# A change to a kernel

A Trainium2 kernel in Tile for eight cores. Each change is traced through the code before it is run; then its result is given, and at the end why.

## The reference

~~~python
import numpy as np
import jax
import jax.numpy as jnp
def _softmax(x, axis=-1):
    return jax.nn.softmax(x, axis=axis)
def _gelu(x):
    return jax.nn.gelu(x, approximate=True)
def _silu(x):
    return jax.nn.silu(x)
def _sigmoid(x):
    return jax.nn.sigmoid(x)
def _layernorm(x, axis=-1, eps=1e-05):
    m = jnp.mean(x, axis=axis, keepdims=True)
    v = jnp.var(x, axis=axis, keepdims=True)
    return (x - m) / jnp.sqrt(v + eps)
def _scatter_add(tgt, idx, src, axis=0):
    return tgt.at[idx].add(src)
def _segment_sum(src, seg, n):
    return jax.ops.segment_sum(src, seg, n)
kernel_name = 'mk_seq_preln_d1_jaxref_r8_932339'
def setup_float32(seed: int=0):
    np.random.seed(seed)
    _w = jnp.asarray
    def _L0_attn_setup():
        import jax, jax.numpy as jnp
        import numpy as np
        B, N, D_IN, D_OUT = (4, 256, 128, 128)
        key = jax.random.key(0)
        k = jax.random.split(key, 6)
        x = jax.random.normal(k[0], (B, N, D_IN), dtype=jnp.float32)
        sc_in = 1.0 / np.sqrt(D_IN)
        sc_out = 1.0 / np.sqrt(D_OUT)
        W_spin = jax.random.uniform(k[1], (D_OUT, D_IN), jnp.float32, -sc_in, sc_in)
        b_spin = jax.random.uniform(k[2], (D_OUT,), jnp.float32, -sc_in, sc_in)
        W_global = jax.random.uniform(k[3], (D_OUT, D_OUT), jnp.float32, -sc_out, sc_out)
        W_J = jax.random.uniform(k[4], (D_OUT, D_OUT), jnp.float32, -sc_out, sc_out)
        beta = jnp.ones((1,), dtype=jnp.float32)
        return {'x': x, 'W_spin': W_spin, 'b_spin': b_spin, 'W_global': W_global, 'W_J': W_J, 'beta': beta}
    _L0_attn_in = _L0_attn_setup()
    def _L0_ffn_setup():
        import jax, jax.numpy as jnp
        import numpy as np
        E, K, D, H = (8, 2, 128, 256)
        B, S = (1, 128)
        def _grouped_swiglu(x_sorted, counts, w1, w2, w3):
            if hasattr(jax.lax, 'ragged_dot'):
                gs = counts.astype(jnp.int32)
                h = jax.nn.silu(jax.lax.ragged_dot(x_sorted, w1, gs)) * jax.lax.ragged_dot(x_sorted, w3, gs)
                return jax.lax.ragged_dot(h, w2, gs)
            pos = jnp.arange(x_sorted.shape[0])
            eid = jnp.searchsorted(jnp.cumsum(counts), pos, side='right')
            out = jnp.zeros((x_sorted.shape[0], w2.shape[-1]), x_sorted.dtype)
            for e in range(w1.shape[0]):
                xm = jnp.where((eid == e)[:, None], x_sorted, 0.0)
                he = jax.nn.silu(xm @ w1[e]) * (xm @ w3[e])
                out = out + he @ w2[e]
            return out
        key = jax.random.key(0)
        k0, k1, k2, k3, k4 = jax.random.split(key, 5)
        sD = 1.0 / np.sqrt(D)
        sH = 1.0 / np.sqrt(H)
        return {'hidden_states': jax.random.normal(k0, (B, S, D), jnp.float32), 'gate_w': jax.random.normal(k1, (E, D), jnp.float32) * sD, 'w1': jax.random.normal(k2, (E, D, H), jnp.float32) * sD, 'w2': jax.random.normal(k3, (E, H, D), jnp.float32) * sH, 'w3': jax.random.normal(k4, (E, D, H), jnp.float32) * sD}
    _L0_ffn_in = _L0_ffn_setup()
    _d = {'L0_attn_x': _L0_attn_in['x'], 'L0_attn_W_spin': _L0_attn_in['W_spin'], 'L0_attn_b_spin': _L0_attn_in['b_spin'], 'L0_attn_W_global': _L0_attn_in['W_global'], 'L0_attn_W_J': _L0_attn_in['W_J'], 'L0_attn_beta': _L0_attn_in['beta'], 'L0_ffn_gate_w': _L0_ffn_in['gate_w'], 'L0_ffn_w1': _L0_ffn_in['w1'], 'L0_ffn_w2': _L0_ffn_in['w2'], 'L0_ffn_w3': _L0_ffn_in['w3']}
    _x0 = _d['L0_attn_x']
    _d['L0_attn_x'] = jax.random.normal(jax.random.fold_in(jax.random.key(0), 1), (2, 1024, 128), dtype=_x0.dtype)
    del _x0
    return _d
def reference_float32(L0_attn_x, L0_attn_W_spin, L0_attn_b_spin, L0_attn_W_global, L0_attn_W_J, L0_attn_beta, L0_ffn_gate_w, L0_ffn_w1, L0_ffn_w2, L0_ffn_w3):
    def _L0_attn_ref(x, W_spin, b_spin, W_global, W_J, beta):
        import jax, jax.numpy as jnp
        import numpy as np
        B, N, D_IN, D_OUT = (4, 256, 128, 128)
        s = jnp.einsum('bni,oi->bno', x, W_spin) + b_spin
        mean_field = jnp.mean(s, axis=1, keepdims=True)
        global_influence = jnp.einsum('bmd,od->bmo', mean_field, W_global)
        energy_fields = jnp.einsum('bnd,od->bno', s, W_J)
        scale = 1.0 / jnp.sqrt(jnp.float32(s.shape[2]))
        scores = jnp.einsum('bnd,bmd->bnm', energy_fields, s) * scale
        affinities = jax.nn.softmax(scores, axis=-1)
        local_field = jnp.einsum('bnm,bmd->bnd', affinities, s)
        return jnp.tanh(beta * (s + global_influence + local_field))
    def _L0_ffn_ref(hidden_states, gate_w, w1, w2, w3):
        import jax, jax.numpy as jnp
        import numpy as np
        E, K, D, H = (8, 2, 128, 256)
        B, S = (1, 128)
        def _grouped_swiglu(x_sorted, counts, w1, w2, w3):
            if hasattr(jax.lax, 'ragged_dot'):
                gs = counts.astype(jnp.int32)
                h = jax.nn.silu(jax.lax.ragged_dot(x_sorted, w1, gs)) * jax.lax.ragged_dot(x_sorted, w3, gs)
                return jax.lax.ragged_dot(h, w2, gs)
            pos = jnp.arange(x_sorted.shape[0])
            eid = jnp.searchsorted(jnp.cumsum(counts), pos, side='right')
            out = jnp.zeros((x_sorted.shape[0], w2.shape[-1]), x_sorted.dtype)
            for e in range(w1.shape[0]):
                xm = jnp.where((eid == e)[:, None], x_sorted, 0.0)
                he = jax.nn.silu(xm @ w1[e]) * (xm @ w3[e])
                out = out + he @ w2[e]
            return out
        x = hidden_states.reshape(-1, D)
        N = x.shape[0]
        scores = jax.nn.softmax(x @ gate_w.T, axis=-1)
        top_scores, sel = jax.lax.top_k(scores, K)
        sel_flat = sel.T.reshape(-1)
        scores_flat = top_scores.T.reshape(-1)
        order = jnp.argsort(sel_flat, stable=True)
        tok_sorted = order % N
        scores_sorted = scores_flat[order]
        counts = jnp.bincount(sel_flat, length=E)
        x_sorted = x[tok_sorted]
        y = _grouped_swiglu(x_sorted, counts, w1, w2, w3)
        weighted = y * scores_sorted[:, None]
        out = jnp.zeros((N, D), x.dtype).at[tok_sorted].add(weighted)
        return out.reshape(hidden_states.shape)
    x = L0_attn_x
    x = x + _L0_attn_ref(_layernorm(x, axis=-1), L0_attn_W_spin, L0_attn_b_spin, L0_attn_W_global, L0_attn_W_J, L0_attn_beta)
    x = x + _L0_ffn_ref(_layernorm(x, axis=-1), L0_ffn_gate_w, L0_ffn_w1, L0_ffn_w2, L0_ffn_w3)
    return x
_drawn_inputs = setup_float32
def setup_float32(seed=0):
    import zlib
    import numpy as np
    out = dict(_drawn_inputs(seed))
    spreads = {}
    factors = {'L0_attn_W_J': 3.144}
    for name, (base, spread) in spreads.items():
        noise = np.random.default_rng([zlib.crc32(name.encode()), seed]).standard_normal(out[name].shape)
        drawn = base * np.exp(spread * noise) if base else spread * noise
        out[name] = jnp.asarray(drawn.astype(out[name].dtype))
    for name, factor in factors.items():
        out[name] = (out[name] * factor).astype(out[name].dtype)
    return out
def setup_inputs():
    return {k: jnp.asarray(v).astype(jnp.bfloat16) for k, v in setup_float32(0).items()}
def reference(**inputs):
    out = reference_float32(**{k: v.astype(jnp.float32) for k, v in inputs.items()})
    return jax.tree.map(lambda v: v.astype(jnp.bfloat16), out)
~~~

## The kernel

This version passes the check below.

~~~python
import math
import concourse.bass as bass
from concourse import mybir
from concourse.libnrt import PhysicalAddress, get_dma_mask_from_physical, logical_to_physical_core_id
ACT = mybir.ActivationFunctionType
ALU = mybir.AluOpType
AX = mybir.AxisListType
ET = mybir.EngineType
BF = mybir.dt.bfloat16
F32 = mybir.dt.float32
I32 = mybir.dt.int32
GROUPS = [list(range(8))]
NK, D, NQ, E, H = 1024, 128, 256, 8, 256
EPS = 1e-5
LIM = 50.0
ORDER = """
bn0 bn1 ag0 bn2 ag1 bn3 ve0 ag2 w2624:0 Tw ag3 bn4 pw0 Bmm ve1 WT bn5 Bs ag4 bn7 pw1 w384:4 Hmm nmr0 Amb ag5 n0_ n1_
Tg ve2 bn6 Hs pw2 nmr1 ag7 betaf w128:0 F0 ag6 n2_ n3_ ve3 xT0 TT pw3 nmr2 w576:1 F1 n5_ Amm n4_ GWm SG1 xT1 AT n6_ V0
GW n7_ F2 ST10 sq sk0 F3 xT2 ST00 xT3 EX10 NR MF nm V1 EX00 ST01 mf fl ST11 sk1 EX01 SG2 PV00 sg w256:3 PV01 EX11 IF
rec0 PV10 fd0 PV11 th0 rec1 rs0 fd1 b20 th1 a20 LOAD v20 rs1 p20 b21 a21 n20 v21 w3648:0 T20 p21 x2T0 w704:0 U100 n21
L0 U102 si00 mx0 T21 U103 df0 x2T1 U101 tg0 mk0 si02 L1 U112 dn0 mx1 U113 rc0 si01 df1 U110 wg0 mk1 e10 G01 tg1 si13
e20 dn1 G00 e30 rc1 U111 gs01 wg1 gm00 G10 si11 G11 gm01 e11 gm10 si10 U300 U301 hs00 gm11 U310 U311 si03 m301 m300
U303 hs11 U313 m303 U302 hs10 D01 m311 U312 m302 hs13 D00 D03 hs12 m310 D02 m313 si12 D10 o0 D11 e21 D13 m312 e31 D12
o1
""".split()
BANK = dict(
    item.split("=")
    for item in """
Bp=1 Tp=0 Hp=2 Gp=4 tp0=5 tp1=6 tp2=2 tp3=4 Ap=3 ST00=6 ST01=1 ST10=5 ST11=4 nrm=3 V0=1 V1=2 gw=7 mfp=7 sgp=0 zp0=5
xp0=7 lp0=2 gb00=1 gb01=2 h100=6 h300=2 Y=4 h101=5 h301=1 h102=1 h302=6 h103=4 h303=5 zp1=3 xp1=0 lp1=3 gb10=5 gb11=6
h110=0 h310=3 h111=3 h311=0 h112=7 h312=1 h113=6 h313=2
""".split()
)
ON = dict(
    item.split("=")
    for item in """
gm01=POOL m300=POOL m310=ACT m311=POOL m312=ACT m313=ACT mf=DVE n1=ACT n2=ACT n4=ACT sg=ACT sk1=DVE xT0=DVE xT1=DVE
xT2=DVE xT3=DVE
""".split()
)
FREE_BANKS = "0123"
def input_shard_spec():
    return {"L0_attn_x": ("core_a", None, None)}
def kernel(tc, ins, outs):
    nc = tc.nc
    PE, DVE, SC, PL, SP = nc.tensor, nc.vector, nc.scalar, nc.gpsimd, nc.sync
    ENG = {"DVE": DVE, "ACT": SC, "POOL": PL}
    x = ins["L0_attn_x"][0]
    out = outs[0]
    with (
        tc.tile_pool(name="sb", bufs=1) as cp,
        tc.tile_pool(name="ps", bufs=1, space=bass.MemoryType.PSUM) as pp,
    ):
        def sb(name, shape, dt=F32):
            return cp.tile(shape, dt, name=name)
        xr = x.rearrange("(c p t) d -> c p t d", c=4, p=128)
        xb = sb("xb", [128, 8, D], BF)
        for arm in tc.SwitchCoreId([ET.SP], n=128):
            own = arm.logical % 4
            for c in range(4):
                SP.dma_start(out=xb[:, 2 * c : 2 * c + 2, :], in_=xr[(own + c) % 4])
        W = sb("W", [128, D], BF)
        Wg = sb("Wg", [128, D], BF)
        WJ = sb("WJ", [128, D], BF)
        bcol = sb("bcol", [128, 1], BF)
        beta = sb("beta", [128, 1], BF)
        gw = sb("gw", [8, D], BF)
        w1 = sb("w1", [128, E, H], BF)
        w3 = sb("w3", [128, E, H], BF)
        w2 = sb("w2", [128, E, 2, D], BF)
        SP.dma_start(out=bcol[:], in_=ins["L0_attn_b_spin"].rearrange("(p o) -> p o", o=1))
        SP.dma_start(out=Wg[:], in_=ins["L0_attn_W_global"][:, :])
        SP.dma_start(out=gw[:], in_=ins["L0_ffn_gate_w"][:, :])
        SP.dma_start(out=beta[:], in_=ins["L0_attn_beta"].rearrange("(o p) -> o p", o=1).to_broadcast([128, 1]))
        SP.dma_start(out=w1[:], in_=ins["L0_ffn_w1"].rearrange("e d h -> d e h"))
        SP.dma_start(out=w3[:], in_=ins["L0_ffn_w3"].rearrange("e d h -> d e h"))
        SP.dma_start(out=w2[:], in_=ins["L0_ffn_w2"].rearrange("e (p c) d -> p e c d", c=2))
        ones = sb("ones", [128, 512], BF)
        ident = sb("ident", [128, 128], BF)
        nident = sb("nident", [128, 128], BF)
        ident2 = sb("ident2", [128, 128], BF)
        scratch = sb("scratch", [128, 1])
        epst = sb("epst", [128, 1])
        nhalf = sb("nhalf", [128, 2])
        ybuf = sb("ybuf", [128, 8, 2, D], BF)
        osb = sb("osb", [128, 2, D], BF)
        st, mv, ve, rstd, nmr = sb("st", [128, 8, 6]), sb("mv", [128, 8, 2]), sb("ve", [128, 8]), sb("rstd", [128, 8]), sb("nmr", [128, 8])
        xn = sb("xn", [128, 8, D], BF)
        xnT = sb("xnT", [128, NK], BF)
        sk = sb("sk", [128, 8, D + 1], BF)
        AT = sb("AT", [128, NQ], BF)
        sq = sb("sq", [128, NQ], BF)
        nmax = sb("nmax", [128, 1])
        flag = sb("flag", [128, 1], I32)
        Bs, Hs, WT = sb("Bs", [128, D], BF), sb("Hs", [128, D], BF), sb("WT", [128, D], BF)
        TT = sb("TT", [128, D + 8], BF)
        WgT, gwT = TT[:, 0:D], TT[:, D : D + 8]
        GW = sb("GW", [128, D], BF)
        betaf = sb("betaf", [128, 1])
        mx, mxb = sb("mx", [128, 2, 2]), sb("mxb", [128, 2], BF)
        PT = sb("PT", [128, 2, 8, 128], BF)
        mf = sb("mf", [128, 1], BF)
        sg = sb("sg", [128, 2, D])
        h, th, fld = sb("h", [128, 2, D]), sb("th", [128, 2, D]), sb("fld", [128, 2, D])
        rden = sb("rden", [128, 2])
        st2, mv2, ve2, rs2 = sb("st2", [128, 2, 6]), sb("mv2", [128, 2, 2]), sb("ve2", [128, 2]), sb("rs2", [128, 2])
        x2 = sb("x2", [128, 2, D], BF)
        x2T = sb("x2T", [128, 2, 128], BF)
        sl = sb("sl", [128, 2, 4, 4, 128], BF)
        hh = sb("hh", [128, 2, 4, 4, 128], BF)
        h3s = sb("h3s", [128, 2, 4, 4, 128], BF)
        top, df, tg, dn, ee, mk = (sb(n, [128, 2, 8]) for n in ("top", "df", "tg", "dn", "ee", "mk"))
        es = sb("es", [128, 2])
        wgt = sb("wgt", [128, 2, 8], BF)
        wgn = sb("wgn", [128, 2, 8])
        xg = sb("xg", [128, 2, E, 128], BF)
        gs = sb("gs", [128, 2, E, 128], BF)
        acc = sb("acc", [128, 2, D])
        live = {}
        def ps(name, shape=(128, 512), dt=F32):
            if name not in live:
                live[name] = pp.tile(list(shape), dt, tag=f"bank{BANK[name]}", name=name)
            return live[name]
        def evac(name, dst, src, scale=1.0):
            if ON.get(name, "ACT") == "ACT":
                SC.activation(out=dst, in_=src, func=ACT.Copy, scale=scale)
            elif scale == 1.0:
                DVE.tensor_copy(out=dst, in_=src)
            else:
                DVE.tensor_scalar(out=dst, in0=src, scalar1=scale, scalar2=None, op0=ALU.mult)
        stages = {}
        def stage(name):
            def put(fn):
                stages[name] = fn
                return fn
            return put
        def filler(cols, bank):
            wt = pp.tile([128, 512], F32, tag=f"bank{bank}", name="warm")
            while cols > 0:
                PE.matmul(wt[:, 0 : min(512, cols)], lhsT=ones[:, 0:128], rhs=ones[:, 0 : min(512, cols)], start=True, stop=True)
                cols -= 512
        def q4(ap):
            return ap.rearrange("p (f q) -> p f q", f=4)
        @stage("Bmm")
        def _():
            PE.matmul(ps("Bp")[:, 0:D], lhsT=WJ[:], rhs=W[:], start=True, stop=True)
        @stage("Bs")
        def _():
            evac("Bs", Bs[:], ps("Bp")[:, 0:D])
        @stage("Tw")
        def _():
            PE.transpose(ps("Tp", [128, D], BF)[:], W[:], ident[:])
        @stage("WT")
        def _():
            evac("WT", WT[:], ps("Tp")[:])
        @stage("Hmm")
        def _():
            PE.matmul(ps("Hp", [128, D])[:], lhsT=W[:], rhs=Bs[:], start=True, stop=True)
        @stage("Hs")
        def _():
            evac("Hs", Hs[:], ps("Hp")[:])
        @stage("Tg")
        def _():
            gp = ps("Gp", [128, D + 8], BF)
            PE.transpose(gp[:, 0:D], Wg[:], ident[:])
            PE.transpose(gp[:, D : D + 8], gw[:], ident[0:8, 0:8])
        @stage("TT")
        def _():
            evac("TT", TT[:], ps("Gp")[:])
        @stage("GWm")
        def _():
            PE.matmul(ps("gw", [128, D])[:], lhsT=W[:], rhs=WgT, start=True, stop=True)
        @stage("GW")
        def _():
            evac("GW", GW[:], ps("gw")[:])
        @stage("betaf")
        def _():
            SC.activation(out=betaf[:], in_=beta[:], func=ACT.Copy)
        def ln1(t):
            @stage(f"bn{t}")
            def _():
                DVE.bn_stats(out=st[:, t, :], in_=xb[:, t, :])
            @stage(f"ag{t}")
            def _():
                DVE.bn_aggr(out=mv[:, t, :], in_=st[:, t, :])
            @stage(f"n{t}_")
            def _():
                on = ON.get(f"n{t}", "DVE")
                if on == "ACT":
                    SC.activation(
                        out=xn[:, t, :], in_=xb[:, t, :], func=ACT.Identity, scale=rstd[:, t : t + 1],
                        bias=nmr[:, t : t + 1],
                    )
                else:
                    ENG[on].tensor_scalar(
                        out=xn[:, t, :], in0=xb[:, t, :], scalar1=mv[:, t, 0:1], scalar2=rstd[:, t : t + 1],
                        op0=ALU.subtract, op1=ALU.mult,
                    )
        def ln1_pair(c):
            s2 = slice(2 * c, 2 * c + 2)
            @stage(f"ve{c}")
            def _():
                DVE.tensor_scalar(out=ve[:, s2], in0=mv[:, s2, 1], scalar1=EPS, scalar2=None, op0=ALU.add)
            @stage(f"pw{c}")
            def _():
                PL.tensor_tensor(out=rstd[:, s2], in0=ve[:, s2], in1=nhalf[:], op=ALU.pow)
            @stage(f"nmr{c}")
            def _():
                DVE.scalar_tensor_tensor(
                    out=nmr[:, s2], in0=mv[:, s2, 0], scalar=-1.0, in1=rstd[:, s2], op0=ALU.mult, op1=ALU.mult
                )
            @stage(f"F{c}")
            def _():
                tp = ps(f"tp{c}", [128, 2 * D], BF)
                for i in range(2):
                    PE.transpose(tp[:, i * D : (i + 1) * D], xn[:, 2 * c + i, :], ident[:])
            @stage(f"xT{c}")
            def _():
                evac(f"xT{c}", xnT[:, c * 256 : (c + 1) * 256], ps(f"tp{c}")[:])
        for t in range(8):
            ln1(t)
        for c in range(4):
            ln1_pair(c)
        @stage("Amb")
        def _():
            PE.matmul(ps("Ap", [128, NQ])[:], lhsT=Bs[:], rhs=bcol[:].to_broadcast([128, NQ]), start=True, stop=False)
        @stage("Amm")
        def _():
            PE.matmul(ps("Ap")[:], lhsT=Hs[:], rhs=xnT[:, 0:NQ], start=False, stop=True)
        @stage("AT")
        def _():
            evac("AT", AT[:], ps("Ap")[:], scale=1.0 / math.sqrt(D))
        @stage("sq")
        def _():
            ENG[ON.get("sq", "DVE")].tensor_tensor(out=sq[:], in0=AT[:], in1=AT[:], op=ALU.mult)
        @stage("NR")
        def _():
            PE.matmul(ps("nrm", [128, NQ])[:], lhsT=ones[:, 0:128], rhs=sq[:], start=True, stop=True)
        @stage("nm")
        def _():
            DVE.tensor_reduce(out=nmax[:], in_=ps("nrm")[:], axis=AX.X, op=ALU.max)
        @stage("fl")
        def _():
            DVE.tensor_scalar(out=flag[:], in0=nmax[:], scalar1=LIM * LIM / D, scalar2=None, op0=ALU.is_gt)
        def scoresT(bank, t, b, stop):
            for i in range(4):
                kt = 4 * b + i
                PE.matmul(
                    bank[:, i * 128 : (i + 1) * 128], lhsT=xnT[:, kt * 128 : (kt + 1) * 128],
                    rhs=AT[:, t * 128 : (t + 1) * 128], start=(i == 0), stop=(stop and i == 3), skip_group_check=True,
                )
        def expo(bank, t, b):
            SC.activation(out=PT[:, t, 4 * b : 4 * b + 4, :], in_=q4(bank[:]), func=ACT.Exp)
        def pv(zp, t, b):
            for kt in range(4 * b, 4 * b + 4):
                PE.matmul(zp[:], lhsT=PT[:, t, kt, :], rhs=sk[:, kt, :], start=(kt == 0), stop=(kt == 7))
        def attention(t):
            for b in range(2):
                stages[f"ST{t}{b}"] = lambda t=t, b=b: scoresT(ps(f"ST{t}{b}"), t, b, True)
                stages[f"EX{t}{b}"] = lambda t=t, b=b: expo(ps(f"ST{t}{b}"), t, b)
                stages[f"PV{t}{b}"] = lambda t=t, b=b: pv(ps(f"zp{t}", [128, D + 1]), t, b)
            @stage(f"rec{t}")
            def _():
                DVE.reciprocal(out=rden[:, t : t + 1], in_=ps(f"zp{t}")[:, D : D + 1])
            @stage(f"fd{t}")
            def _():
                DVE.scalar_tensor_tensor(
                    out=fld[:, t, :], in0=ps(f"zp{t}")[:, 0:D], scalar=rden[:, t : t + 1], in1=sg[:, t, :],
                    op0=ALU.mult, op1=ALU.add,
                )
            @stage(f"th{t}")
            def _():
                SC.activation(out=th[:, t, :], in_=fld[:, t, :], func=ACT.Tanh, scale=betaf[:])
            @stage(f"rs{t}")
            def _():
                DVE.tensor_tensor(out=h[:, t, :], in0=th[:, t, :], in1=xb[:, t, :], op=ALU.add)
            @stage(f"b2{t}")
            def _():
                DVE.bn_stats(out=st2[:, t, :], in_=h[:, t, :])
            @stage(f"a2{t}")
            def _():
                DVE.bn_aggr(out=mv2[:, t, :], in_=st2[:, t, :])
            @stage(f"v2{t}")
            def _():
                DVE.tensor_scalar(out=ve2[:, t : t + 1], in0=mv2[:, t, 1:2], scalar1=EPS, scalar2=None, op0=ALU.add)
            @stage(f"p2{t}")
            def _():
                PL.tensor_tensor(out=rs2[:, t : t + 1], in0=ve2[:, t : t + 1], in1=nhalf[:, 0:1], op=ALU.pow)
            @stage(f"n2{t}")
            def _():
                DVE.tensor_scalar(
                    out=x2[:, t, :], in0=h[:, t, :], scalar1=mv2[:, t, 0:1], scalar2=rs2[:, t : t + 1],
                    op0=ALU.subtract, op1=ALU.mult,
                )
            @stage(f"T2{t}")
            def _():
                PE.transpose(ps(f"xp{t}", [128, 128], BF)[:], x2[:, t, :], ident[:])
            @stage(f"x2T{t}")
            def _():
                if ON.get(f"x2T{t}", "DVE") == "DVE":
                    DVE.tensor_copy(out=x2T[:, t, :], in_=ps(f"xp{t}")[:])
                else:
                    SC.activation(out=x2T[:, t, :], in_=ps(f"xp{t}")[:], func=ACT.Copy)
        for t in range(2):
            attention(t)
        def values(g):
            @stage(f"V{g}")
            def _():
                vp = ps(f"V{g}", [128, 4, D])
                for i in range(4):
                    kt = 4 * g + i
                    PE.matmul(vp[:, i, :], lhsT=xnT[:, kt * 128 : (kt + 1) * 128], rhs=WT[:], start=True, stop=True)
            stages[f"sk{g}"] = lambda: evac(f"sk{g}", sk[:, 4 * g : 4 * g + 4, 0:D], ps(f"V{g}")[:])
        for g in range(2):
            values(g)
        @stage("MF")
        def _():
            mp = ps("mfp", [128, 1])
            for kt in range(8):
                PE.matmul(mp[:], lhsT=xn[:, kt, :], rhs=ones[:, 0:1], start=(kt == 0), stop=(kt == 7))
        @stage("mf")
        def _():
            evac("mf", mf[:], ps("mfp")[:], scale=1.0 / NK)
        @stage("SG1")
        def _():
            sp = ps("sgp", [128, 2, D])
            for t in range(2):
                PE.matmul(
                    sp[:, t, :], lhsT=xnT[:, t * 128 : (t + 1) * 128], rhs=WT[:], start=(t == 0), stop=False,
                    skip_group_check=True,
                )
                for rhs in (WgT, ident2[:]):
                    PE.matmul(
                        sp[:, t, :], lhsT=bcol[:].to_broadcast([128, 128]), rhs=rhs, start=False, stop=False,
                        skip_group_check=True,
                    )
        @stage("SG2")
        def _():
            sp = ps("sgp")
            for t in range(2):
                PE.matmul(
                    sp[:, t, :], lhsT=mf[:].to_broadcast([128, 128]), rhs=GW[:], start=False, stop=True,
                    skip_group_check=True,
                )
        @stage("sg")
        def _():
            if ON.get("sg", "DVE") == "DVE":
                DVE.tensor_copy(out=sg[:], in_=ps("sgp")[:])
            else:
                SC.activation(out=sg[:], in_=ps("sgp")[:], func=ACT.Copy)
        @stage("LOAD")
        def _():
            SC.activation(out=scratch[:], in_=epst[:], func=ACT.Silu)
        def safe_softmax():
            for t in range(2):
                banks = [pp.tile([128, 512], F32, tag=f"bank{FREE_BANKS[i]}", name="Ss") for i in range(2)]
                for hf in range(2):
                    PE.matmul(
                        banks[hf][:], lhsT=AT[:, t * 128 : (t + 1) * 128], rhs=xnT[:, hf * 512 : (hf + 1) * 512],
                        start=True, stop=True,
                    )
                    DVE.tensor_reduce(out=mx[:, t, hf : hf + 1], in_=banks[hf][:], axis=AX.X, op=ALU.max)
                DVE.tensor_tensor(out=mxb[:, t : t + 1], in0=mx[:, t, 0:1], in1=mx[:, t, 1:2], op=ALU.max)
                for b in range(2):
                    bank = pp.tile([128, 512], F32, tag=f"bank{FREE_BANKS[b]}", name="STs")
                    scoresT(bank, t, b, False)
                    PE.matmul(
                        q4(bank[:]), lhsT=mxb[:, t : t + 1].to_broadcast([128, 128]),
                        rhs=nident[:].unsqueeze(1).to_broadcast([128, 4, 128]), start=False, stop=True,
                        skip_group_check=True,
                    )
                    expo(bank, t, b)
            for b in range(2):
                pv(ps("zp0"), 0, b)
        def router(t):
            @stage(f"L{t}")
            def _():
                PE.matmul(ps(f"lp{t}", [128, 8])[:], lhsT=x2T[:, t, :], rhs=gwT, start=True, stop=True)
            @stage(f"mx{t}")
            def _():
                DVE.max(out=top[:, t, :], in_=ps(f"lp{t}")[:])
            @stage(f"df{t}")
            def _():
                DVE.tensor_scalar(
                    out=df[:, t, :], in0=ps(f"lp{t}")[:], scalar1=top[:, t, 0:1], scalar2=None, op0=ALU.subtract
                )
            @stage(f"mk{t}")
            def _():
                DVE.tensor_scalar(
                    out=mk[:, t, :], in0=ps(f"lp{t}")[:], scalar1=top[:, t, 1:2], scalar2=2.0, op0=ALU.is_ge, op1=ALU.mult
                )
            @stage(f"tg{t}")
            def _():
                SC.activation(out=tg[:, t, :], in_=df[:, t, :], func=ACT.Tanh, scale=0.5)
            @stage(f"dn{t}")
            def _():
                DVE.tensor_scalar(
                    out=dn[:, t, :], in0=tg[:, t, :], scalar1=-1.0, scalar2=1.0, op0=ALU.mult, op1=ALU.add
                )
            @stage(f"rc{t}")
            def _():
                DVE.reciprocal(out=dn[:, t, :], in_=dn[:, t, :])
            @stage(f"wg{t}")
            def _():
                DVE.scalar_tensor_tensor(
                    out=wgt[:, t, :], in0=dn[:, t, :], scalar=0.5, in1=mk[:, t, :], op0=ALU.subtract, op1=ALU.mult
                )
            @stage(f"e1{t}")
            def _():
                DVE.tensor_scalar(
                    out=ee[:, t, :], in0=dn[:, t, :], scalar1=2.0, scalar2=-1.0, op0=ALU.mult, op1=ALU.add
                )
            @stage(f"e2{t}")
            def _():
                DVE.tensor_reduce(out=es[:, t : t + 1], in_=ee[:, t, :], axis=AX.X, op=ALU.add)
            @stage(f"e3{t}")
            def _():
                DVE.reciprocal(out=es[:, t : t + 1], in_=es[:, t : t + 1])
            @stage(f"wn{t}")
            def _():
                DVE.tensor_scalar(out=wgn[:, t, :], in0=wgt[:, t, :], scalar1=es[:, t : t + 1], scalar2=None, op0=ALU.mult)
        raw = [[p for p in range(4) if ON.get(f"raw{t}{p}") == "1"] for t in range(2)]
        first = {}
        def gates(t, g):
            es4 = [e for p in (2 * g, 2 * g + 1) if p not in raw[t] for e in (2 * p, 2 * p + 1)]
            if not es4:
                return
            n = len(es4)
            sl4 = slice(es4[0], es4[0] + n)
            on = ON.get(f"gm{t}{g}", "DVE")
            @stage(f"G{t}{g}")
            def _():
                gb = ps(f"gb{t}{g}", [128, 4, 128])
                for i, e in enumerate(es4):
                    PE.matmul(
                        gb[:, i, :], lhsT=wgt[:, t, e : e + 1].to_broadcast([128, 128]), rhs=ident[:], start=True, stop=True
                    )
            @stage(f"gs{t}{g}")
            def _():
                SC.activation(out=gs[:, t, sl4, :], in_=ps(f"gb{t}{g}")[:, 0:n, :], func=ACT.Copy)
            @stage(f"gm{t}{g}")
            def _():
                (PL if on == "POOL" else DVE).tensor_tensor(
                    out=xg[:, t, sl4, :], in0=ps(f"gb{t}{g}")[:, 0:n, :] if on == "DVE" else gs[:, t, sl4, :],
                    in1=x2T[:, t, :].unsqueeze(1).to_broadcast([128, n, 128]), op=ALU.mult,
                )
        def mm_up(hp, w, t, p, rhs):
            for i in range(2):
                for c in range(2):
                    PE.matmul(hp[:, 2 * i + c, :], lhsT=w[:, 2 * p + i, c::2], rhs=rhs(2 * p + i), start=True, stop=True)
        def pair(t, p):
            on = ON.get(f"m3{t}{p}", "DVE")
            @stage(f"U1{t}{p}")
            def _():
                mm_up(ps(f"h1{t}{p}", [128, 4, 128]), w1, t, p, lambda e: x2T[:, t, :])
            @stage(f"si{t}{p}")
            def _():
                SC.activation(out=sl[:, t, p], in_=ps(f"h1{t}{p}")[:], func=ACT.Silu)
            @stage(f"U3{t}{p}")
            def _():
                mm_up(
                    ps(f"h3{t}{p}", [128, 4, 128]), w3, t, p,
                    (lambda e: x2T[:, t, :]) if p in raw[t] else (lambda e: xg[:, t, e, :]),
                )
            @stage(f"hs{t}{p}")
            def _():
                SC.activation(out=h3s[:, t, p], in_=ps(f"h3{t}{p}")[:], func=ACT.Copy)
            @stage(f"m3{t}{p}")
            def _():
                (PL if on == "POOL" else DVE).tensor_tensor(
                    out=hh[:, t, p], in0=ps(f"h3{t}{p}")[:] if on == "DVE" else h3s[:, t, p], in1=sl[:, t, p], op=ALU.mult
                )
            @stage(f"D{t}{p}")
            def _():
                for i in range(2):
                    for c in range(2):
                        e = 2 * p + i
                        if p in raw[t]:
                            y = ps(f"yq{t}", [128, 4, D])[:, 2 * raw[t].index(p) + i, :]
                            key, start = f"yq{t}", f"yq{t}" not in first
                        else:
                            y = ps("Y", [128, 2, D])[:, t, :]
                            key, start = "Y", "Y" not in first
                        first[key] = True
                        PE.matmul(
                            y, lhsT=hh[:, t, p, 2 * i + c, :], rhs=w2[:, e, c, :], start=start, stop=(c == 1),
                            skip_group_check=True,
                        )
        def gated_sum(t):
            todo = [e for p in raw[t] for e in (2 * p, 2 * p + 1)]
            for i, e in enumerate(todo):
                @stage(f"y{t}{e}")
                def _(i=i, e=e):
                    DVE.scalar_tensor_tensor(
                        out=acc[:, t, :], in0=ps(f"yq{t}")[:, i, :], scalar=wgn[:, t, e : e + 1],
                        in1=acc[:, t, :] if i else h[:, t, :], op0=ALU.mult, op1=ALU.add,
                    )
            @stage(f"o{t}")
            def _():
                DVE.scalar_tensor_tensor(
                    out=osb[:, t, :], in0=ps("Y")[:, t, :], scalar=es[:, t : t + 1],
                    in1=acc[:, t, :] if todo else h[:, t, :], op0=ALU.mult, op1=ALU.add,
                )
        for t in range(2):
            router(t)
            for g in range(2):
                gates(t, g)
            for p in range(4):
                pair(t, p)
            gated_sum(t)
        with tc.manual_schedule(engines={ET.PE, ET.DVE, ET.Activation, ET.Pool}):
            PL.dma_start(out=W[:], in_=ins["L0_attn_W_spin"][:, :])
            PL.dma_start(out=WJ[:], in_=ins["L0_attn_W_J"][:, :])
            DVE.memset(ones[:], 1.0)
            DVE.memset(epst[:], 0.0)
            PL.affine_select(
                out=ident[:], in_=ones[:, 0:128], pattern=[[-1, 128]], compare_op=ALU.is_equal,
                fill=0.0, base=0, channel_multiplier=1,
            )
            SC.activation(out=scratch[:], in_=epst[:], func=ACT.Exp)
            DVE.memset(nhalf[:], -0.5)
            DVE.memset(sk[:, :, D : D + 1], 1.0)
            DVE.memset(ybuf[:].bitcast(F32), 0.0)
            DVE.tensor_scalar(out=nident[:], in0=ident[:], scalar1=-1.0, scalar2=None, op0=ALU.mult)
            DVE.tensor_scalar(out=ident2[:], in0=ident[:], scalar1=2.0, scalar2=None, op0=ALU.mult)
            for name in ORDER:
                if name == "IF":
                    unsafe = nc.values_load(
                        flag[0:1, 0:1], engines=[ET.PE, ET.DVE, ET.Activation], min_val=0, max_val=1,
                        skip_runtime_bounds_check_because="a comparison gives 0 or 1",
                    )
                    with tc.If(unsafe > 0):
                        safe_softmax()
                elif name[0] == "w" and ":" in name:
                    cols, bank = name[1:].split(":")
                    filler(int(cols), bank)
                else:
                    stages[name]()
        with tc.collective(replica_groups=GROUPS, shared_outs=[ybuf[:]], sems=2) as cc:
            for arm in tc.SwitchCoreId([ET.Pool], n=128):
                rank = arm.logical % 8
                if rank == 0:
                    total = 0
                    for r in range(1, 8):
                        src = logical_to_physical_core_id(arm.logical + r, arm.node_id_4)
                        total += bin(get_dma_mask_from_physical(src, arm.pa.phys)).count("1")
                    cc.wait_entry_barrier(synchronizes=[ybuf[:]])
                    for t in range(2):
                        cc.wait_inc(cc.sems[t], total, acquire=[ybuf[:, :, t, :]])
                else:
                    dst = logical_to_physical_core_id(arm.logical - rank, arm.node_id_4)
                    pa = PhysicalAddress.from_phys(dst, node_id=arm.node_id_4)
                    for t in range(2):
                        cc.remote_dma(
                            ybuf[:, rank, t, :], osb[:, t, :], remote_sem=cc.sems[t], pid=pa.pnc,
                            routing_id=pa.rid, dma_engine_mask=get_dma_mask_from_physical(arm.pa.phys, dst),
                        )
        orow = out.rearrange("b n d -> (b n) d").rearrange("(r p t) d -> p r t d", r=8, p=128)
        SP.dma_start(out=orow[:, 0], in_=osb[:])
        for t in range(2):
            SP.dma_start(out=orow[:, 1:8, t], in_=ybuf[:, 1:8, t, :])
~~~

## The check

Each version is built for the chip and then run in the instruction-level simulator with its race detector on. The run must end, and the outputs must be finite and agree with the reference within bounds. A version can fail by a data race, a semaphore race, a deadlock, NaN or inf, wrong values, a read of memory that it has not written, or a refusal by the build. The simulator fills memory that was never written with NaN and refuses most reads of bytes that still belong to an earlier tile. Tile gives a tile its slot at its first write; tiles of one tag take their slots in the order in which the code first writes them, while other ready work may be reordered; a deadlock over slots is found when the kernel is built.

## Change 1, to the kernel above

~~~diff
--- before.py
+++ after.py
@@ -15,8 +15,8 @@
 LIM = 50.0
 ORDER = """
 bn0 bn1 ag0 bn2 ag1 bn3 ve0 ag2 w2624:0 Tw ag3 bn4 pw0 Bmm ve1 WT bn5 Bs ag4 bn7 pw1 w384:4 Hmm nmr0 Amb ag5 n0_ n1_
-Tg ve2 bn6 Hs pw2 nmr1 ag7 betaf w128:0 F0 ag6 n2_ n3_ ve3 xT0 TT pw3 nmr2 w576:1 F1 n5_ Amm n4_ GWm SG1 xT1 AT n6_ V0
-GW n7_ F2 ST10 sq sk0 F3 xT2 ST00 xT3 EX10 NR MF nm V1 EX00 ST01 mf fl ST11 sk1 EX01 SG2 PV00 sg w256:3 PV01 EX11 IF
+Tg ve2 bn6 Hs pw2 nmr1 ag7 betaf w128:0 F0 ag6 n2_ n3_ ve3 xT0 TT pw3 nmr2 w576:1 F1 n5_ Amm n4_ GWm xT1 AT n6_ V0 GW
+n7_ F2 ST10 sq sk0 F3 xT2 ST00 xT3 EX10 NR MF nm V1 EX00 ST01 mf fl ST11 sk1 EX01 SG1 SG2 PV00 sg w256:3 PV01 EX11 IF
 rec0 PV10 fd0 PV11 th0 rec1 rs0 fd1 b20 th1 a20 LOAD v20 rs1 p20 b21 a21 n20 v21 w3648:0 T20 p21 x2T0 w704:0 U100 n21
 L0 U102 si00 mx0 T21 U103 df0 x2T1 U101 tg0 mk0 si02 L1 U112 dn0 mx1 U113 rc0 si01 df1 U110 wg0 mk1 e10 G01 tg1 si13
 e20 dn1 G00 e30 rc1 U111 gs01 wg1 gm00 G10 si11 G11 gm01 e11 gm10 si10 U300 U301 hs00 gm11 U310 U311 si03 m301 m300
@@ -54,6 +54,7 @@
         def sb(name, shape, dt=F32):
             return cp.tile(shape, dt, name=name)
         xr = x.rearrange("(c p t) d -> c p t d", c=4, p=128)
+        xo = x.rearrange("(c t p) d -> c p t d", c=4, p=128)
         xb = sb("xb", [128, 8, D], BF)
         for arm in tc.SwitchCoreId([ET.SP], n=128):
             own = arm.logical % 4
@@ -72,6 +73,9 @@
         SP.dma_start(out=Wg[:], in_=ins["L0_attn_W_global"][:, :])
         SP.dma_start(out=gw[:], in_=ins["L0_ffn_gate_w"][:, :])
         SP.dma_start(out=beta[:], in_=ins["L0_attn_beta"].rearrange("(o p) -> o p", o=1).to_broadcast([128, 1]))
+        xq = sb("xq", [128, 2, D], BF)
+        for arm in tc.SwitchCoreId([ET.SP], n=128):
+            SP.dma_start(out=xq[:], in_=xo[arm.logical % 4])
         SP.dma_start(out=w1[:], in_=ins["L0_ffn_w1"].rearrange("e d h -> d e h"))
         SP.dma_start(out=w3[:], in_=ins["L0_ffn_w3"].rearrange("e d h -> d e h"))
         SP.dma_start(out=w2[:], in_=ins["L0_ffn_w2"].rearrange("e (p c) d -> p e c d", c=2))
@@ -80,13 +84,16 @@
         nident = sb("nident", [128, 128], BF)
         ident2 = sb("ident2", [128, 128], BF)
         scratch = sb("scratch", [128, 1])
+        opened = sb("opened", [128, 1])
         epst = sb("epst", [128, 1])
         nhalf = sb("nhalf", [128, 2])
-        ybuf = sb("ybuf", [128, 8, 2, D], BF)
+        ybuf = nc.dram_tensor("ybuf", [8, 2, 128, D], BF)
         osb = sb("osb", [128, 2, D], BF)
         st, mv, ve, rstd, nmr = sb("st", [128, 8, 6]), sb("mv", [128, 8, 2]), sb("ve", [128, 8]), sb("rstd", [128, 8]), sb("nmr", [128, 8])
         xn = sb("xn", [128, 8, D], BF)
         xnT = sb("xnT", [128, NK], BF)
+        xnq = xnT[:, 0:NQ].rearrange("d (t p) -> d p t", t=2)
+        xqT = sb("xqT", [128, 2, 128], BF)
         sk = sb("sk", [128, 8, D + 1], BF)
         AT = sb("AT", [128, NQ], BF)
         sq = sb("sq", [128, NQ], BF)
@@ -226,7 +233,7 @@
             PE.matmul(ps("Ap", [128, NQ])[:], lhsT=Bs[:], rhs=bcol[:].to_broadcast([128, NQ]), start=True, stop=False)
         @stage("Amm")
         def _():
-            PE.matmul(ps("Ap")[:], lhsT=Hs[:], rhs=xnT[:, 0:NQ], start=False, stop=True)
+            PE.matmul(ps("Ap")[:], lhsT=Hs[:], rhs=xnq, start=False, stop=True)
         @stage("AT")
         def _():
             evac("AT", AT[:], ps("Ap")[:], scale=1.0 / math.sqrt(D))
@@ -273,7 +280,7 @@
                 SC.activation(out=th[:, t, :], in_=fld[:, t, :], func=ACT.Tanh, scale=betaf[:])
             @stage(f"rs{t}")
             def _():
-                DVE.tensor_tensor(out=h[:, t, :], in0=th[:, t, :], in1=xb[:, t, :], op=ALU.add)
+                DVE.tensor_tensor(out=h[:, t, :], in0=th[:, t, :], in1=xq[:, t, :], op=ALU.add)
             @stage(f"b2{t}")
             def _():
                 DVE.bn_stats(out=st2[:, t, :], in_=h[:, t, :])
@@ -323,10 +330,11 @@
             evac("mf", mf[:], ps("mfp")[:], scale=1.0 / NK)
         @stage("SG1")
         def _():
+            PL.tensor_copy(out=xqT[:], in_=xnT[:, 0:NQ].rearrange("d (p t) -> d t p", t=2))
             sp = ps("sgp", [128, 2, D])
             for t in range(2):
                 PE.matmul(
-                    sp[:, t, :], lhsT=xnT[:, t * 128 : (t + 1) * 128], rhs=WT[:], start=(t == 0), stop=False,
+                    sp[:, t, :], lhsT=xqT[:, t, :], rhs=WT[:], start=(t == 0), stop=False,
                     skip_group_check=True,
                 )
                 for rhs in (WgT, ident2[:]):
@@ -520,7 +528,7 @@
             SC.activation(out=scratch[:], in_=epst[:], func=ACT.Exp)
             DVE.memset(nhalf[:], -0.5)
             DVE.memset(sk[:, :, D : D + 1], 1.0)
-            DVE.memset(ybuf[:].bitcast(F32), 0.0)
+            DVE.memset(opened[:], 0.0)
             DVE.tensor_scalar(out=nident[:], in0=ident[:], scalar1=-1.0, scalar2=None, op0=ALU.mult)
             DVE.tensor_scalar(out=ident2[:], in0=ident[:], scalar1=2.0, scalar2=None, op0=ALU.mult)
             for name in ORDER:
@@ -536,7 +544,7 @@
                     filler(int(cols), bank)
                 else:
                     stages[name]()
-        with tc.collective(replica_groups=GROUPS, shared_outs=[ybuf[:]], sems=2) as cc:
+        with tc.collective(replica_groups=GROUPS, shared_outs=[ybuf[:, :, :, :], opened[:]], sems=2) as cc:
             for arm in tc.SwitchCoreId([ET.Pool], n=128):
                 rank = arm.logical % 8
                 if rank == 0:
@@ -544,18 +552,20 @@
                     for r in range(1, 8):
                         src = logical_to_physical_core_id(arm.logical + r, arm.node_id_4)
                         total += bin(get_dma_mask_from_physical(src, arm.pa.phys)).count("1")
-                    cc.wait_entry_barrier(synchronizes=[ybuf[:]])
+                    cc.wait_entry_barrier(synchronizes=[ybuf[:, :, :, :]])
                     for t in range(2):
-                        cc.wait_inc(cc.sems[t], total, acquire=[ybuf[:, :, t, :]])
+                        cc.wait_inc(cc.sems[t], total, acquire=[ybuf[:, t, :, :]])
                 else:
                     dst = logical_to_physical_core_id(arm.logical - rank, arm.node_id_4)
                     pa = PhysicalAddress.from_phys(dst, node_id=arm.node_id_4)
                     for t in range(2):
                         cc.remote_dma(
-                            ybuf[:, rank, t, :], osb[:, t, :], remote_sem=cc.sems[t], pid=pa.pnc,
+                            ybuf[rank, t, :, :], osb[:, t, :], remote_sem=cc.sems[t], pid=pa.pnc,
                             routing_id=pa.rid, dma_engine_mask=get_dma_mask_from_physical(arm.pa.phys, dst),
                         )
-        orow = out.rearrange("b n d -> (b n) d").rearrange("(r p t) d -> p r t d", r=8, p=128)
-        SP.dma_start(out=orow[:, 0], in_=osb[:])
-        for t in range(2):
-            SP.dma_start(out=orow[:, 1:8, t], in_=ybuf[:, 1:8, t, :])
+        orow = out.rearrange("b n d -> (b n) d").rearrange("(r t p) d -> r t p d", r=8, p=128)
+        for arm in tc.SwitchCoreId([ET.SP], n=128):
+            if arm.logical % 8 == 0:
+                SP.dma_start(out=orow[0].rearrange("t p d -> p t d"), in_=osb[:])
+                for t in range(2):
+                    SP.dma_start(out=orow[1:8, t], in_=ybuf[1:8, t, :, :])
~~~

### Trace

1. Hunks in order.
- ORDER: `SG1` moves from after `GWm` to after `EX01`, directly before `SG2`. Bank 0 (`sgp`) is involved.
- `xo`: a view "(c t p) d -> c p t d" of x in DRAM.
- `xq` [128,2,128] bf16: filled on SP in a second `SwitchCoreId`.
- `opened` [128,1] is added. `ybuf` becomes a DRAM tensor [8,2,128,128].
- `xnq`: view of `xnT[:, 0:NQ]`, "d (t p) -> d p t". `xqT` [128,2,128] bf16 in SBUF.
- `Amm`: rhs becomes `xnq`.
- `rs{t}`: residual comes from `xq`.
- `SG1`: a Pool copy fills `xqT`, and the lhsT becomes `xqT[:, t, :]`.
- The memset of `ybuf` becomes a memset of `opened`.
- Collective: `shared_outs`, barrier, acquire and remote destination follow the new `ybuf` shape.
- Output: `orow` is "(r t p) d -> r t p d", and stores happen only on rank 0.

2. ORDER and bank 0. Users of bank 0 in first-write order are `w2624:0`, `Tp`, `w128:0`, `sgp`, the `Ss` and `STs` tiles inside `IF`, `w3648:0` and later ones. Does anything between the old and new place of `SG1` first-write bank 0? The stages there use `V0`=1, `ST10`=5, `ST00`=6, `nrm`=3, `mfp`=7, `V1`=2, `ST01`=1, `ST11`=4. None is bank 0. `sg` reads `sgp` after `SG2` and before `IF`, whose `FREE_BANKS[0]` is bank 0. The tag order has no cycle.

3. `SG1` accumulation. `start=(t == 0)` clears the written bits of the whole bank over the four quadrants, per the Trainium skill's PSUM page. The t=1 half then overwrites on its first matmul and accumulates afterwards. `SG2` adds with start False. `PV00`, which starts a group in bank 5, does not touch it. Closed.

4. What order do tokens have in `xnT`? `xr` is "(c p t) d", so `xb[p, 2c+t]` is row 256c' + 2p + t, with c' the rotated chunk. `F0` transposes `xn[:, i, :]` into columns i*128 + p. So own-chunk column i*128+p holds token 2p+i: column 0 is token 0, column 1 is token 2, column 2 is token 4, column 128 is token 1, column 255 is token 255.

5. `Amm`. `xnq` at (p,t) is column t*128+p, which is token 2p+t, at flat place 2p+t. First places: flat 0 is column 0, token 0; flat 1 is column 128, token 1; flat 2 is column 1, token 2. Last: flat 255 is column 255, token 255. So `AT` column j is token j, natural order. `Amb` adds a column-constant term, so permutation does not matter. The pattern stays in one row, steps 1 and 128 elements, legal for a moving operand. The output is 2-D [128,256] while rhs is [128,128,2]; both carry 256 elements. Whether the builder asks for equal ranks is not shown, and the Trainium skill does not say; the kernel's `q4(bank[:])` elsewhere pairs equal ranks, so a small doubt stays open.

6. Scores and values. `scoresT` uses `AT[:, t*128:(t+1)*128]`, so PT columns for t are tokens t*128+q. Keys in `xnT` and `sk` keep one common order, untouched. `zp{t}` row p is therefore token t*128+p. `nmax` takes a maximum over all columns and is indifferent to order.

7. `rs{t}`. `xo` gives `xq[p,t]` = row 256*own + 128t + p, matching `zp{t}`. It is filled by one SP DMA inside each arm before any read, under a tile name that Tile tracks. Size is 512 bytes per partition; freeing the 4 KiB `ybuf` more than pays for it and `xqT`. Closed.

8. `SG1` lhsT. Required: `xqT[:, t, p]` is token 128t+p, because `sgp[:, t, :]` lands in `sg[:, t, :]`, and `fd{t}` adds it to `zp{t}`. The line is `in_=xnT[:, 0:NQ].rearrange("d (p t) -> d t p", t=2)`. Here the column is split with t fastest, so place (t,p) takes column 2p+t.
- t=0, p=0: column 0, token 0; required 0. Agrees.
- t=0, p=1: column 2, token 4; required 1.
- t=0, p=64: column 128, token 1; required 64.
- t=1, p=0: column 1, token 2; required 128.
- t=1, p=127: column 255, token 255; required 255. Agrees.
Required is flat j from column (j%2)*128 + j//2, the `xnq` view. The copy instead takes flat j from column 2(j%128) + j//128, the inverse permutation. The two differ almost everywhere.

9. Does any later line undo it? `SG1`'s other terms broadcast `bcol` over all rows, and `SG2` broadcasts `mf`, so neither depends on token. `fd` adds `sg[:, t, :]` row by row, and `th`, `rs`, and the output follow `zp`'s order. So the `s` term inside the tanh belongs to another token.

10. How large is the error? Layer-normed inputs have unit variance, W is uniform in ±0.088 with 128 terms, so s has spread about 0.088/√3 * √128, near 0.58. Swapping tokens alters the tanh argument by about 0.8 typically. h, the second layernorm, the router choice and the output all move. That is far beyond bf16 rounding, yet finite.

11. Pool copy. `xnT` and `xqT` are SBUF, both bf16; GpSimd may read SBUF. `xT0` writes columns 0 to 255 before, and PE reads `xqT` after through Tile's dependencies. `pw` instructions precede it on Pool. No cycle: the copy needs only `xT0`.

12. Collective. `ybuf[rank, t, :, :]` is [128,128], as is `osb[:, t, :]`. Ranks 1 to 7 write disjoint rows; `wait_inc` acquires `ybuf[:, t, :, :]` with the unchanged `total`. Row 0 is never written and never read, since the stores take `ybuf[1:8, t, :, :]`. Removing the memset removes only a local writer of that buffer. How the builder orders the raw DRAM tensor against the SP stores beyond `acquire` is not shown.

13. Output. Rank r holds tokens 256r+128t+p, which is `orow[r, t, p]`; the store of `osb` uses "t p d -> p t d", matching. Other ranks now leave their output unwritten; previously they stored data of no use for the full result. Whether those are inspected is not printed.

14. Weighing. The token permutation in `SG1` is certain on every schedule and gives finite wrong results. Possible earlier refusals (rank mismatch in `Amm`, unwritten outputs on other ranks) rest on unseen builder or check behaviour. The forecast is wrong values.

Verdict before the run: it gives wrong values (chance of passing: 3 in 100).

### Result

The version gave wrong values.

~~~text
AssertionError: relative error 6.090623e-01 > 2e-2
assert 0.6090622629474365 < 0.02
~~~

## Trying a fix

Step 8 found this fault. The relative error 6.090623e-01, against the bound 2e-2, fits its mismatch: the Pool copy in `SG1` fills `xqT` by the inverse permutation, so `sg[:, t, :]` meets other tokens in `zp{t}`. Flat place 2p+t must take column t*128+p.

~~~diff
--- before.py
+++ after.py
@@ -331,5 +331,8 @@
         @stage("SG1")
         def _():
-            PL.tensor_copy(out=xqT[:], in_=xnT[:, 0:NQ].rearrange("d (p t) -> d t p", t=2))
+            PL.tensor_copy(
+                out=xqT[:].rearrange("d a (q t) -> d a q t", t=2),
+                in_=xnT[:, 0:NQ].rearrange("d (t a q) -> d a q t", t=2, a=2),
+            )
             sp = ps("sgp", [128, 2, D])
             for t in range(2):
~~~

Place (a, 2q+t) of `xqT` now takes column 128t+64a+q, which holds token 128a+2q+t, the row that `zp{a}` carries. Both operands have shape [128, 2, 64, 2] and 256 elements per partition, so space and dependencies stay as they were. The new risk is a refusal of three free dimensions, which is unlikely. A second fault in the DRAM `ybuf` path or the rank 0 stores could still show behind the first. Chance of passing: 88 in 100.

The patched version passed the check.

The run confirms the new `xqT` order and accepts the three free dimensions of both operands; the patched version was not run on a chip. The patch cures the fault, adds no ordering and gives up no part of the change. The same copy serves both halves of `SG1`, and the printed code shows no other place to mend. The DRAM `ybuf` and rank 0 store hunks passed only together with the rest, so neither is proven alone.

## Why change 1 failed

The rule that decides the case comes from the code: rows that are added to each other must carry the same token, so `Amm` and the `SG1` term, whose rows now meet `xq` and the output in natural order, have to undo the "(c p t)" order of `xr` by the same map. The keys and values only have to share one order with each other. Before the change nothing had to be undone: `xnT` columns, `xb` and the "(r p t) d" output shared one order. A chip would follow the same access patterns and be wrong too (not run).

The trace in hindsight. The forecast was right, by the real cause. Steps 8 and 9 decided it, and they hold: the column formulas and the sampled places recount correctly, and no later line undoes the permutation. Step 2's list of the stages in between leaves out `F2` and `F3` (`tp2`=2, `tp3`=4); neither is bank 0, so its conclusion holds.

Step 5 left open whether `Amm` may pair a 2-D output with a 3-D rhs. The run reached the comparison, and the patched version keeps that line, so the builder accepts it. Steps 12 and 13 left open the ordering of the DRAM `ybuf` against the SP stores and the unwritten outputs on other ranks. The patched version keeps both, so this check does not object; that says nothing about a chip.

To carry over. When a change re-orders tokens by rearranged views, write the column for place 1 and another interior place in every consumer whose rows must match by token: "(p t)" and "(t p)" splits are inverse maps that agree at places 0 and 255, so end points prove nothing.
